# Perceiver layer: context cross-attention, decayed gated self-attention, quantized feed-forward network

A Trainium2 kernel in Tile, and a series of changes to it. Each change is traced through the code, then its result is given.

The kernel computes one layer for 128 latent rows that attend to 12544 context rows, taken as 49 pairs of 128-row blocks. A prologue projects the queries and folds the key weights into seven operands per column half, each split into a high and a low `F32R` part; `scores` then forms the score blocks with seven products on TensorE, keeps a running maximum and spills the blocks to DRAM. The weighing loop runs 196 steps: it reloads scores, applies the exponential on ScalarE, splits the result and accumulates eight PSUM banks `pu`, while VectorE adds up `lsum`. Value and output projections, the decayed self-attention and a feed-forward part with rounded weights follow. Semaphores and slots come from the tile framework, and pools are opened and closed as stacks on two sides of SBUF.

## The inputs

The reference program's inputs, by name, type and shape:

~~~text
x: float32 [1, 128, 512]
ctx_2048: float32 [1, 12544, 512]
L0_xattn_Wq: float32 [512, 2048]
L0_xattn_Wk: float32 [512, 2048]
L0_xattn_Wv: float32 [512, 2048]
L0_xattn_Wo: float32 [2048, 512]
L0_attn_log_decay: float32 [16]
L0_attn_Wq: float32 [512, 512]
L0_attn_Wk: float32 [512, 512]
L0_attn_Wv: float32 [512, 512]
L0_attn_Wo: float32 [512, 512]
L0_attn_Wg1: float32 [512, 32]
L0_attn_Wg2: float32 [32, 512]
L0_attn_norm_w: float32 [512]
L0_ffn_w1: float32 [2048, 512]
L0_ffn_b1: float32 [2048]
L0_ffn_ln_g: float32 [2048]
L0_ffn_ln_b: float32 [2048]
L0_ffn_w2: float32 [512, 2048]
L0_ffn_b2: float32 [512]
~~~

## The kernel

This version passes the check below.

~~~python
from contextlib import ExitStack
import concourse.bass as bass
import concourse.tile as tile
from concourse import bass_isa, mybir
from concourse.masks import make_identity
from concourse._compat import with_exitstack
F32 = mybir.dt.float32
F32R = mybir.dt.float32r
BF16 = mybir.dt.bfloat16
I32 = mybir.dt.int32
AF = mybir.ActivationFunctionType
ALU = mybir.AluOpType
AX = mybir.AxisListType
P = 128
D = 512
NC = D // P
H = 16
HD = 128
LHD = D // H
G = 4
NG = H // G
S = 12544
NP = S // (2 * P)
FF = 2048
NF = FF // P
EPS = 1e-5
MAGIC = 12582912.0
@with_exitstack
def tile_perceiver_layer(
    ctx: ExitStack,
    tc: tile.TileContext,
    x: bass.AP,
    c: bass.AP,
    cT: bass.AP,
    x_wq: bass.AP,
    x_wkT: bass.AP,
    x_wv: bass.AP,
    x_wo: bass.AP,
    log_decay: bass.AP,
    a_wq: bass.AP,
    a_wk: bass.AP,
    a_wv: bass.AP,
    a_wo: bass.AP,
    a_wg1: bass.AP,
    a_wg2: bass.AP,
    a_norm_w: bass.AP,
    w1T: bass.AP,
    b1: bass.AP,
    ln_g: bass.AP,
    ln_b: bass.AP,
    w2T: bass.AP,
    b2: bass.AP,
    out: bass.AP,
):
    nc = tc.nc
    PSUM = bass.MemoryType.PSUM
    const = ctx.enter_context(tc.tile_pool(name="const", bufs=1))
    small = ctx.enter_context(tc.tile_pool(name="small", bufs=8))
    dram = ctx.enter_context(tc.tile_pool(name="dram", bufs=1, space=bass.MemoryType.DRAM))
    x0 = const.tile([P, D], F32, name="x0")
    nc.sync.dma_start(out=x0, in_=x)
    x1 = const.tile([P, D], F32, name="x1")
    ident = const.tile([P, P], F32, name="ident")
    make_identity(nc, ident)
    def col(name):
        return small.tile([P, 1], F32, tag="col_" + name, name=name)
    def row_rsqrt(src, mult=1.0):
        t = small.tile(list(src.shape), F32, tag="rsq", name="rsq")
        nc.vector.tensor_scalar(t, src, mult, EPS, ALU.mult, ALU.add)
        nc.scalar.activation(t, t, AF.Sqrt)
        r = small.tile(list(src.shape), F32, tag="rsr", name="rsr")
        nc.vector.reciprocal(r, t)
        return r
    def layernorm(dst, src, width):
        n = width // 512
        st = small.tile([P, n, 6], F32, tag="bn", name="bn")
        for i in range(n):
            nc.vector.bn_stats(out=st[:, i, :], in_=src[:, i * 512 : (i + 1) * 512])
        mv = small.tile([P, 2], F32, tag="mv", name="mv")
        nc.vector.bn_aggr(out=mv, in_=st)
        r = row_rsqrt(mv[:, 1:2])
        nc.vector.tensor_scalar(dst, src, mv[:, 0:1], r, ALU.subtract, ALU.mult)
    sc_d = [[dram.tile([P, 2, 1024], F32, name=f"sc{i}_{f}") for f in range(2)] for i in range(NP)]
    S1, S2, S3, S4, A11, A12, A22, A21 = range(8)
    B11, B21, B22, T1, T2, T3, T4 = range(7)
    att = ExitStack()
    ctp = att.enter_context(tc.tile_pool(name="ct", bufs=2))
    kqx = ExitStack()
    kqp = kqx.enter_context(tc.tile_pool(name="kq", bufs=1, side="right"))
    kqh = [[kqp.tile([P, 2, 512], F32R, name=f"kqh{f}_{s}") for s in range(7)] for f in range(2)]
    kql = [[kqp.tile([P, 2, 512], F32R, name=f"kql{f}_{s}") for s in range(7)] for f in range(2)]
    def load_ct(i):
        raw = ctp.tile([P, 8, 2, P], F32, tag="raw", name="ctr", bufs=1)
        nc.sync.dma_start(out=raw[:, A11:, :, :], in_=cT[i])
        return raw
    def split_ct(raw):
        r = lambda s: raw[:, s, :, :]
        nc.vector.tensor_tensor(r(S1), r(A21), r(A22), ALU.add)
        nc.vector.tensor_tensor(r(S3), r(A11), r(A21), ALU.subtract)
        nc.vector.tensor_tensor(r(S2), r(S1), r(A11), ALU.subtract)
        nc.vector.tensor_tensor(r(S4), r(A12), r(S2), ALU.subtract)
        hi = ctp.tile([P, 7, 2, P], F32R, tag="hi", name="cth")
        lo = ctp.tile([P, 7, 2, P], F32R, tag="lo", name="ctl")
        nc.scalar.copy(hi, raw[:, :7, :, :])
        nc.vector.tensor_tensor(lo, raw[:, :7, :, :], hi, ALU.subtract)
        return hi, lo
    with tc.tile_pool(name="pro", bufs=3) as pro, tc.tile_pool(name="pro1", bufs=1) as pro1, tc.tile_pool(
        name="ps_pro", bufs=2, space=PSUM
    ) as ps_pro:
        def load_w(h2):
            hs = slice(h2 * 256, (h2 + 1) * 256)
            wq = pro.tile([P, NC, 256], F32, tag="wq", name="wq")
            nc.sync.dma_start(out=wq, in_=x_wq[:, hs].rearrange("(c p) e -> p c e", p=P))
            wk = pro.tile([P, 2, D], F32, tag="wk", name="wk")
            nc.sync.dma_start(out=wk, in_=x_wkT[hs, :].rearrange("(h p) d -> p h d", p=P))
            return wq, wk
        ws = [load_w(h2) for h2 in range(3)]
        raw0 = load_ct(0)
        xn = pro.tile([P, D], F32, tag="qT", name="xn", bufs=2)
        layernorm(xn, x0, D)
        xnT = pro1.tile([P, NC, P], F32, name="xnT")
        pt = ps_pro.tile([P, NC, P], F32, tag="q", name="pt")
        for i in range(NC):
            nc.tensor.transpose(pt[:, i, :], xn[:, i * P : (i + 1) * P], ident)
        nc.vector.tensor_copy(xnT, pt)
        def project_q(wq):
            pq = ps_pro.tile([P, 2, P], F32, tag="q", name="pq")
            for j in range(2):
                for cc in range(NC):
                    nc.tensor.matmul(
                        pq[:, j, :],
                        lhsT=wq[:, cc, j * HD : (j + 1) * HD],
                        rhs=xnT[:, cc, :],
                        start=(cc == 0),
                        stop=(cc == NC - 1),
                    )
            qT = pro.tile([P, 2, P], F32, tag="qT", name="qT", bufs=2)
            nc.scalar.mul(qT, pq, HD**-0.5)
            return qT
        def project_k(h2, wk, qT, rawb):
            pk = ps_pro.tile([P, 2, 2, 256], F32, tag="k", name="pk")
            for cc in range(NC):
                for j in range(2):
                    nc.tensor.matmul(
                        pk[:, cc // 2, cc % 2, j * P : (j + 1) * P],
                        lhsT=wk[:, j, cc * P : (cc + 1) * P],
                        rhs=qT[:, j, :],
                        start=True,
                        stop=True,
                    )
            g, o = h2 // 2 % 2, h2 % 2 * 256
            nc.scalar.copy(rawb[:, :, g, :, o : o + 256], pk)
        def operands(f, rawb):
            b11, b12, b21, b22 = (rawb[:, a, b, :, :] for a in range(2) for b in range(2))
            def put(s, v):
                hi, lo = kqh[f][s], kql[f][s]
                nc.scalar.copy(hi, v)
                nc.vector.tensor_tensor(lo, v, hi, ALU.subtract)
            put(B11, b11)
            t1 = ctp.tile([P, 2, 512], F32, tag="hi", name="t1")
            nc.vector.tensor_tensor(t1, b12, b11, ALU.subtract)
            t2 = ctp.tile([P, 2, 512], F32, tag="lo", name="t2")
            nc.vector.tensor_tensor(t2, b22, t1, ALU.subtract)
            put(T2, t2)
            nc.vector.tensor_tensor(t2, b21, t2, ALU.subtract)
            put(T1, t1)
            nc.vector.tensor_tensor(t1, b22, b12, ALU.subtract)
            put(T3, t1)
            put(B21, b21)
            put(T4, t2)
            put(B22, b22)
        qT = project_q(ws[0][0])
        for h2 in range(8):
            if h2 + 3 < 8:
                ws.append(load_w(h2 + 3))
            nxt = project_q(ws[h2 + 1][0]) if h2 + 1 < 8 else None
            if h2 % 4 == 0:
                rawb = pro1.tile([P, 2, 2, 2, 512], F32, tag="rawb", name="rawb")
            project_k(h2, ws[h2][1], qT, rawb)
            qT = nxt
            if h2 % 4 == 3:
                operands(h2 // 4, rawb)
            if h2 == 3:
                cur = split_ct(raw0)
    mbp = att.enter_context(tc.tile_pool(name="mb", bufs=1))
    mb = [mbp.tile([P, 1024], F32, name=f"mb{f}") for f in range(2)]
    iop = att.enter_context(tc.tile_pool(name="io", bufs=3))
    p1 = ExitStack()
    mxp = p1.enter_context(tc.tile_pool(name="mx", bufs=1))
    mx = [mxp.tile([P, 1024], F32, name=f"mx{f}") for f in range(2)]
    tmp = p1.enter_context(tc.tile_pool(name="tmp", bufs=1))
    psx = ExitStack()
    ps_s = psx.enter_context(tc.tile_pool(name="ps_s", bufs=8, space=PSUM))
    def scores(i, f, hi, lo):
        def product(ps, a, b, first):
            n = 0
            for cc in range(2):
                for lt, rt in ((lo, kqh), (hi, kql), (hi, kqh)):
                    nc.tensor.matmul(
                        ps, lhsT=lt[:, a, cc, :], rhs=rt[f][b][:, cc, :], start=(first and n == 0), stop=(n == 5),
                        skip_group_check=True,
                    )
                    n += 1
            return ps
        def bank():
            return ps_s.tile([P, 512], F32, tag="s", name="ps")
        so = iop.tile([P, 2, 1024], F32, tag="io", name="so")
        c11, c12, c21, c22 = (so[:, j, b * 512 : (b + 1) * 512] for j in range(2) for b in range(2))
        p1s = tmp.tile([P, 512], F32, tag="p1", name="p1s")
        u2 = tmp.tile([P, 512], F32, tag="u2", name="u2")
        u3 = tmp.tile([P, 512], F32, tag="u3", name="u3")
        p1 = product(bank(), A11, B11, True)
        nc.scalar.copy(p1s, p1)
        p6 = product(bank(), S2, T2, True)
        nc.vector.tensor_tensor(u2, p6, p1s, ALU.add)
        p7 = product(bank(), S3, T3, True)
        nc.vector.tensor_tensor(u3, p7, u2, ALU.add)
        p5 = product(bank(), S1, T1, True)
        nc.vector.tensor_tensor(c22, p5, u3, ALU.add)
        p4 = product(bank(), A22, T4, True)
        nc.vector.tensor_tensor(c21, p4, u3, ALU.add)
        product(p1, A12, B21, False)
        nc.scalar.copy(c11, p1)
        product(p5, S4, B22, False)
        def finish():
            nc.vector.tensor_tensor(c12, p5, u2, ALU.add)
            if i == 0:
                nc.vector.tensor_tensor(mx[f], so[:, 0, :], so[:, 1, :], ALU.max)
            else:
                for j in range(2):
                    nc.vector.tensor_tensor(mx[f], mx[f], so[:, j, :], ALU.max)
            nc.sync.dma_start(out=sc_d[i][f], in_=so)
        return finish
    units = [(i, f) for i in range(NP - 2) for f in range(2)]
    units += [(i, f) for f in range(2) for i in (NP - 2, NP - 1)]
    cts = {0: cur}
    last = None
    for i, f in units:
        if i + 1 not in cts and i + 1 < NP:
            raw = load_ct(i + 1)
        last = scores(i, f, *cts[i])
        if (i, f) != units[-1]:
            last()
        if i + 1 not in cts and i + 1 < NP and (f == 1 or i == NP - 2):
            cts[i + 1] = split_ct(raw)
        if (i, f) == (NP - 1, 0):
            nc.gpsimd.partition_all_reduce(mb[0], mx[0], P, bass_isa.ReduceOp.max)
    kqx.close()
    prx = ExitStack()
    prp = prx.enter_context(tc.tile_pool(name="pr", bufs=2, side="right", reuse_waits="tile"))
    seq = tc.keep_in_program_order
    def load_pair(i, f):
        si = iop.tile([P, 2, 1024], F32, tag="io", name="si")
        nc.sync.dma_start(out=si, in_=sc_d[i][f])
        raw = ctp.tile([P, 2, D], F32, tag="raw", name="cr", bufs=1)
        nc.sync.dma_start(out=raw, in_=c[i])
        return si, raw
    def split_pair(raw):
        hi = ctp.tile([P, 2, D], F32R, tag="hi", name="ch")
        lo = ctp.tile([P, 2, D], F32R, tag="lo", name="cl")
        seq(nc.scalar.copy(hi, raw))
        seq(nc.vector.tensor_tensor(lo, raw, hi, ALU.subtract))
        return hi, lo
    def soften(si, j, f):
        s = si[:, j, :]
        seq(nc.vector.tensor_tensor(s, s, mb[f], ALU.subtract))
        seq(nc.scalar.activation(s, s, AF.Exp))
        ph = prp.tile([P, 1024], F32R, tag="ph", name="ph", bufs=3)
        seq(nc.scalar.copy(ph, s))
        return s, ph
    def split(pr, ph):
        pl = prp.tile([P, 1024], F32R, tag="pl", name="pl", bufs=2)
        seq(nc.vector.tensor_tensor(pl, pr, ph, ALU.subtract))
        return pl
    def weigh(pu, j, ch, cl, ph, pl, first, last):
        for b in range(2):
            for cc in range(NC):
                cs = slice(cc * P, (cc + 1) * P)
                bs = slice(b * 512, (b + 1) * 512)
                for n, (lt, rt) in enumerate(((cl, ph), (ch, pl), (ch, ph))):
                    nc.tensor.matmul(
                        pu[b][cc], lhsT=lt[:, j, cs], rhs=rt[:, bs], start=(first and n == 0), stop=(last and n == 2)
                    )
    steps = [(f, i, j) for f in range(2) for i in range(NP) for j in range(2)]
    pairs, halves, soft, low = {}, {}, {}, {}
    def prefetch(k):
        if k < len(steps):
            f, i, j = steps[k]
            if j == 0:
                pairs[f, i] = load_pair(i, f)
    def start(k):
        if k < len(steps):
            f, i, j = steps[k]
            soft[k] = soften(pairs[f, i][0], j, f)
    def cut(k):
        if k < len(steps):
            f, i, j = steps[k]
            if j == 0:
                halves[f, i] = split_pair(pairs[f, i][1])
    def low_part(k):
        if k < len(steps):
            low[k] = split(*soft[k])
    def total(k):
        if k < len(steps):
            f, i, j = steps[k]
            if i == 0 and j == 0:
                seq(nc.vector.tensor_copy(lsum[f], soft[k][0]))
            else:
                seq(nc.vector.tensor_tensor(lsum[f], lsum[f], soft[k][0], ALU.add))
    prefetch(0)
    start(0)
    cut(0)
    last()
    psx.close()
    nc.gpsimd.partition_all_reduce(mb[1], mx[1], P, bass_isa.ReduceOp.max)
    p1.close()
    keep = ExitStack()
    keepp = keep.enter_context(tc.tile_pool(name="keep", bufs=1, reuse_waits="tile"))
    uT = [keepp.tile([P, NC, 1024], F32, name=f"uT{f}") for f in range(2)]
    lsum = [keepp.tile([P, 1024], F32, name=f"lsum{f}") for f in range(2)]
    rl = [keepp.tile([P, 1024], F32, name=f"rl{f}") for f in range(2)]
    with tc.tile_pool(name="ps_u", bufs=1, space=PSUM, reuse_waits="tile") as ps_u:
        low_part(0)
        start(1)
        total(0)
        prefetch(2)
        for k, (f, i, j) in enumerate(steps):
            first, last = i == 0 and j == 0, i == NP - 1 and j == 1
            if first:
                pu = [[ps_u.tile([P, 512], F32, name=f"pu{b}_{cc}") for cc in range(NC)] for b in range(2)]
            if k > 0 and first:
                for b in range(2):
                    for cc in range(NC):
                        dst = uT[f - 1][:, cc, b * 512 : (b + 1) * 512]
                        if cc % 2 == 0:
                            seq(nc.vector.tensor_copy(dst, old[b][cc]))
                        else:
                            seq(nc.scalar.copy(dst, old[b][cc]))
                nc.gpsimd.partition_all_reduce(rl[f - 1], lsum[f - 1], P, bass_isa.ReduceOp.add)
            low_part(k + 1)
            start(k + 2)
            cut(k + 2)
            total(k + 1)
            prefetch(k + 3)
            weigh(pu, j, *halves[f, i], soft.pop(k)[1], low.pop(k), first, last)
            old = pu
            if i == 2 and j == 0 and f == 1:
                nc.vector.reciprocal(rl[0], rl[0])
        for b in range(2):
            for cc in range(NC):
                dst = uT[1][:, cc, b * 512 : (b + 1) * 512]
                if cc % 2 == 0:
                    nc.vector.tensor_copy(dst, old[b][cc])
                else:
                    nc.scalar.copy(dst, old[b][cc])
        nc.gpsimd.partition_all_reduce(rl[1], lsum[1], P, bass_isa.ReduceOp.add)
    nc.vector.reciprocal(rl[1], rl[1])
    prx.close()
    wpool = ctx.enter_context(tc.tile_pool(name="w", bufs=4, side="right"))
    ps_s = ctx.enter_context(tc.tile_pool(name="ps_o", bufs=1, space=PSUM))
    ps_t = ctx.enter_context(tc.tile_pool(name="ps_t", bufs=2, space=PSUM))
    ps_v = ctx.enter_context(tc.tile_pool(name="ps_v", bufs=2, space=PSUM))
    ps_m = ctx.enter_context(tc.tile_pool(name="ps_m", bufs=2, space=PSUM))
    def by_cols(w, g):
        t = wpool.tile([P, NC, 512], F32, tag="w", name="w")
        nc.sync.dma_start(out=t, in_=w[:, g * 512 : (g + 1) * 512].rearrange("(c p) e -> p c e", p=P))
        return t
    def by_rows(w, g):
        t = wpool.tile([P, 4, D], F32, tag="w", name="w")
        nc.sync.dma_start(out=t, in_=w[g * 512 : (g + 1) * 512, :].rearrange("(h p) d -> p h d", p=P))
        return t
    def transpose_into(dst, src, n):
        for i0 in range(0, n, 4):
            k = min(4, n - i0)
            pt = ps_t.tile([P, 4, P], F32, tag="t", name="pt")
            for i in range(k):
                nc.tensor.transpose(pt[:, i, :], src[:, (i0 + i) * P : (i0 + i + 1) * P], ident)
            if (i0 // 4) % 2 == 0:
                nc.vector.tensor_copy(dst[:, i0 : i0 + k, :], pt[:, :k, :])
            else:
                nc.scalar.copy(dst[:, i0 : i0 + k, :], pt[:, :k, :])
    po = ps_s.tile([P, 2, 512], F32, tag="s", name="po")
    with tc.tile_pool(name="heads", bufs=2) as heads:
        cTs = {}
        def values(g):
            f, b = g // 2, g % 2
            wv = by_cols(x_wv, g)
            pc = ps_m.tile([P, G, P], F32, tag="m", name="pc")
            for j in range(G):
                for cc in range(NC):
                    nc.tensor.matmul(
                        pc[:, j, :],
                        lhsT=wv[:, cc, j * HD : (j + 1) * HD],
                        rhs=uT[f][:, cc, b * 512 + j * P : b * 512 + (j + 1) * P],
                        start=(cc == 0),
                        stop=(cc == NC - 1),
                    )
            cTs[g] = heads.tile([P, G, P], F32, tag="cT", name="cTg")
            nc.vector.tensor_tensor(
                cTs[g].rearrange("p a b -> p (a b)"), pc.rearrange("p a b -> p (a b)"),
                rl[f][:, b * 512 : (b + 1) * 512], ALU.mult,
            )
        def outs(g):
            wo = by_rows(x_wo, g)
            for j in range(G):
                h = g * G + j
                nc.tensor.matmul(po[:, 0, :], lhsT=cTs[g][:, j, :], rhs=wo[:, j, :], start=(h == 0), stop=(h == H - 1))
        for g in range(NG + 1):
            if g < NG:
                values(g)
            if g > 0:
                outs(g - 1)
    nc.vector.tensor_tensor(x1, po[:, 0, :], x0, ALU.add)
    keep.close()
    att.close()
    post = ctx.enter_context(tc.tile_pool(name="post", bufs=1))
    a_w = [by_rows(w, 0) for w in (a_wq, a_wk, a_wv, a_wo)]
    wg1 = post.tile([P, NC, P], F32, name="wg1")
    nc.gpsimd.memset(wg1, 0.0)
    nc.sync.dma_start(out=wg1[:, :, :LHD], in_=a_wg1.rearrange("(c p) k -> p c k", p=P))
    wg2 = post.tile([P, D], F32, name="wg2")
    nc.gpsimd.memset(wg2, 0.0)
    nc.sync.dma_start(out=wg2[:LHD, :], in_=a_wg2)
    ld = post.tile([P, H], F32, name="ld")
    nc.sync.dma_start(out=ld, in_=log_decay.partition_broadcast(P))
    w1 = [post.tile([P, FF], F32, name=f"w1_{i}") for i in range(NC)]
    for i in range(NC):
        nc.sync.dma_start(out=w1[i], in_=w1T[i * P : (i + 1) * P, :])
    w2 = [post.tile([P, 4, D], F32, name=f"w2_{i}") for i in range(4)]
    for i in range(4):
        nc.sync.dma_start(out=w2[i], in_=w2T[i * 512 : (i + 1) * 512, :].rearrange("(f p) d -> p f d", p=P))
    rows = {}
    rpool = ctx.enter_context(tc.tile_pool(name="rows", bufs=1))
    for name, ap, n in (("nw", a_norm_w, D), ("b2", b2, D), ("b1", b1, FF), ("lg", ln_g, FF), ("lb", ln_b, FF)):
        rows[name] = rpool.tile([P, n], F32, name="row_" + name)
        nc.sync.dma_start(out=rows[name], in_=ap.partition_broadcast(P))
    di = post.tile([P, P], I32, name="di")
    nc.gpsimd.iota(di, pattern=[[1, P]], base=0, channel_multiplier=-1)
    df = post.tile([P, P], F32, name="df")
    nc.vector.tensor_copy(df, di)
    nc.vector.tensor_scalar_max(df, df, 0.0)
    decay = post.tile([P, H, P], F32, tag="decay_h", name="decay")
    for h in range(H):
        nc.scalar.activation(decay[:, h, :], df, AF.Exp, scale=ld[:, h : h + 1])
    nc.gpsimd.affine_select(
        out=decay, in_=decay, pattern=[[0, H], [1, P]], compare_op=ALU.is_ge, fill=0.0, base=0, channel_multiplier=-1
    )
    work = ctx.enter_context(tc.tile_pool(name="work", bufs=1, side="right"))
    ones = post.tile([P, P], F32, name="ones")
    nc.gpsimd.memset(ones, 1.0)
    def weight_quant(tiles, engine, name):
        parts = post.tile([P, 2, 2], F32, name=name + "_parts")
        for i, t in enumerate(tiles):
            nc.vector.tensor_reduce(
                parts[:, i // 2, i % 2 : i % 2 + 1], t, AX.XY if len(t.shape) == 3 else AX.X, ALU.add,
                apply_absolute_value=True,
            )
        part = post.tile([P, 2], F32, name=name + "_part")
        nc.vector.tensor_reduce(part, parts, AX.X, ALU.add)
        pt = ps_v.tile([P, 2], F32, tag="v", name="pt")
        nc.tensor.matmul(pt, lhsT=ones, rhs=part, start=True, stop=True)
        m = post.tile([P, 1], F32, name=name + "_m")
        nc.vector.tensor_reduce(m, pt, AX.X, ALU.add)
        nc.vector.tensor_scalar(m, m, 1.0 / (FF * D), EPS, ALU.mult, ALU.max)
        s = post.tile([P, 1], F32, name=name + "_s")
        nc.vector.reciprocal(s, m)
        for t in tiles:
            engine.tensor_scalar(t, t, s, MAGIC, ALU.mult, ALU.add)
            engine.tensor_scalar(t, t, MAGIC + 1.0, MAGIC - 1.0, ALU.min, ALU.max)
            engine.tensor_scalar(t, t, -MAGIC, 1.0, ALU.add, ALU.mult)
        return m
    m1 = weight_quant(w1, nc.vector, "wq1")
    m2 = weight_quant(w2, nc.gpsimd, "wq2")
    wq, wk, wv, wo = a_w
    xa = work.tile([P, D], F32, tag="xa", name="xa")
    layernorm(xa, x1, D)
    xaT = work.tile([P, NC, P], F32, tag="xaT", name="xaT")
    transpose_into(xaT, xa, NC)
    def project_T(w):
        pp = ps_m.tile([P, NC, P], F32, tag="m", name="pp")
        for e in range(NC):
            for cc in range(NC):
                nc.tensor.matmul(
                    pp[:, e, :],
                    lhsT=w[:, cc, e * P : (e + 1) * P],
                    rhs=xaT[:, cc, :],
                    start=(cc == 0),
                    stop=(cc == NC - 1),
                )
        return pp
    def project(lhsT, w, n):
        pp = ps_v.tile([P, D], F32, tag="v", name="pp")
        for i in range(n):
            nc.tensor.matmul(pp, lhsT=lhsT[:, i, :], rhs=w[:, i, :], start=(i == 0), stop=(i == n - 1))
        return pp
    qd = post.tile([P, NC, 4, P], F32, name="qd")
    nc.gpsimd.memset(qd, 0.0)
    pq = project_T(wq)
    for r in range(4):
        rr = slice(r * LHD, (r + 1) * LHD)
        nc.scalar.activation(qd[rr, :, r, :], pq[rr, :, :], AF.Silu)
    kT = work.tile([P, NC, P], F32, tag="kT", name="kT")
    nc.scalar.activation(kT, project_T(wk), AF.Silu)
    v = work.tile([P, D], F32, tag="v", name="v")
    nc.scalar.activation(v, project(xaT, wv, NC), AF.Silu)
    pg = ps_m.tile([P, P], F32, tag="m", name="pg")
    for cc in range(NC):
        nc.tensor.matmul(pg, lhsT=wg1[:, cc, :], rhs=xaT[:, cc, :], start=(cc == 0), stop=(cc == NC - 1))
    g1T = work.tile([P, P], F32, tag="g1T", name="g1T")
    nc.vector.tensor_copy(g1T, pg)
    pgate = ps_v.tile([P, D], F32, tag="v", name="pgate")
    nc.tensor.matmul(pgate, lhsT=g1T, rhs=wg2, start=True, stop=True)
    gate = work.tile([P, D], F32, tag="gate", name="gate")
    nc.scalar.activation(gate, pgate, AF.Sigmoid)
    po2 = ps_s.tile([P, 2, 512], F32, tag="s", name="po2")
    for e in range(NC):
        psc = ps_m.tile([P, 4, P], F32, tag="m", name="psc")
        nc.tensor.matmul(psc, lhsT=kT[:, e, :], rhs=qd[:, e, :, :], start=True, stop=True)
        sc = work.tile([P, 4, P], F32, tag="sc", name="sc", bufs=2)
        nc.vector.tensor_tensor(sc, psc, decay[:, 4 * e : 4 * e + 4, :], ALU.mult)
        for r in range(4):
            cs = slice((4 * e + r) * LHD, (4 * e + r + 1) * LHD)
            nc.tensor.matmul(po2[:, 0, cs], lhsT=sc[:, r, :], rhs=v[:, cs], start=True, stop=True)
    og = work.tile([P, D], F32, tag="og", name="og")
    nc.vector.tensor_tensor(og, po2[:, 0, :], gate, ALU.mult)
    sq = work.tile([P, D], F32, tag="sq", name="sq")
    nc.vector.tensor_tensor(sq, og, og, ALU.mult)
    ss = small.tile([P, H], F32, tag="ss", name="ss")
    nc.vector.tensor_reduce(ss, sq.rearrange("p (h e) -> p h e", h=H), AX.X, ALU.add)
    rg = row_rsqrt(ss, 1.0 / LHD)
    ogh = og.rearrange("p (h e) -> p h e", h=H)
    nc.vector.tensor_tensor(ogh, ogh, rg.unsqueeze(2).broadcast_to([P, H, LHD]), ALU.mult)
    nc.vector.tensor_tensor(og, og, rows["nw"], ALU.mult)
    ogT = work.tile([P, NC, P], F32, tag="ogT", name="ogT")
    transpose_into(ogT, og, NC)
    x2 = post.tile([P, D], F32, name="x2")
    nc.vector.tensor_tensor(x2, project(ogT, wo, NC), x1, ALU.add)
    def rms_quant(y, width, m, name):
        sq = work.tile([P, width], F32, tag="hT", name="qsq")
        sm = col("sm")
        nc.scalar.activation(sq, y, AF.Square, accum_out=sm)
        r = row_rsqrt(sm, 1.0 / width)
        nc.vector.tensor_scalar_mul(y, y, r)
        am = col("am")
        nc.vector.tensor_reduce(am, y, AX.X, ALU.max, apply_absolute_value=True)
        nc.vector.tensor_scalar_max(am, am, EPS)
        s = col("s")
        nc.vector.reciprocal(s, am)
        nc.vector.tensor_scalar_mul(s, s, 127.0)
        nc.vector.tensor_scalar(y, y, s, MAGIC, ALU.mult, ALU.add)
        nc.vector.tensor_scalar(y, y, MAGIC + 127.0, MAGIC - 128.0, ALU.min, ALU.max)
        nc.vector.tensor_scalar_add(y, y, -MAGIC)
        dq = col("dq")
        nc.vector.tensor_scalar(dq, am, m, 1.0 / 127.0, ALU.mult, ALU.mult)
        return dq
    xf = work.tile([P, D], F32, tag="xa", name="xf")
    layernorm(xf, x2, D)
    dq1 = rms_quant(xf, D, m1, "q1")
    xfT = work.tile([P, NC, P], F32, tag="xaT", name="xfT")
    transpose_into(xfT, xf, NC)
    hb = post.tile([P, FF], F32, tag="decay_h", name="hb")
    for f in range(4):
        fs = slice(f * 512, (f + 1) * 512)
        ph = ps_m.tile([P, 512], F32, tag="m", name="ph")
        for cc in range(NC):
            nc.tensor.matmul(ph, lhsT=xfT[:, cc, :], rhs=w1[cc][:, fs], start=(cc == 0), stop=(cc == NC - 1))
        nc.vector.scalar_tensor_tensor(hb[:, fs], ph, dq1, rows["b1"][:, fs], ALU.mult, ALU.add)
        nc.scalar.activation(hb[:, fs], hb[:, fs], AF.Silu)
        nc.scalar.activation(hb[:, fs], hb[:, fs], AF.Gelu)
    layernorm(hb, hb, FF)
    nc.vector.tensor_tensor(hb, hb, rows["lg"], ALU.mult)
    nc.vector.tensor_tensor(hb, hb, rows["lb"], ALU.add)
    dq2 = rms_quant(hb, FF, m2, "q2")
    hT = work.tile([P, NF, P], F32, tag="hT", name="hT")
    transpose_into(hT, hb, NF)
    py = ps_v.tile([P, D], F32, tag="v", name="py")
    for f in range(NF):
        nc.tensor.matmul(py, lhsT=hT[:, f, :], rhs=w2[f // 4][:, f % 4, :], start=(f == 0), stop=(f == NF - 1))
    y = work.tile([P, D], F32, tag="y", name="y")
    nc.vector.scalar_tensor_tensor(y, py, dq2, rows["b2"], ALU.mult, ALU.add)
    nc.vector.tensor_tensor(y, y, x2, ALU.add)
    nc.sync.dma_start(out=out, in_=y)
def kernel(
    x, ctx_2048, L0_xattn_Wq, L0_xattn_Wk, L0_xattn_Wv, L0_xattn_Wo, L0_attn_log_decay, L0_attn_Wq, L0_attn_Wk,
    L0_attn_Wv, L0_attn_Wo, L0_attn_Wg1, L0_attn_Wg2, L0_attn_norm_w, L0_ffn_w1, L0_ffn_b1, L0_ffn_ln_g,
    L0_ffn_ln_b, L0_ffn_w2, L0_ffn_b2,
):
    import numpy as np
    import concourse.bacc as bacc
    from concourse.bass_utils import run_bass_kernel_spmd
    context = np.asarray(ctx_2048)[0].reshape(NP, P, 2, NC, P)
    given = {
        "x": np.asarray(x)[0],
        "c": context.reshape(NP, P, 2, D),
        "cT": context.transpose(0, 4, 2, 3, 1).reshape(NP, P, 4, 2, P)[:, :, [0, 1, 3, 2]],
        "x_wq": L0_xattn_Wq,
        "x_wkT": np.asarray(L0_xattn_Wk).T,
        "x_wv": L0_xattn_Wv,
        "x_wo": L0_xattn_Wo,
        "log_decay": L0_attn_log_decay,
        "a_wq": L0_attn_Wq,
        "a_wk": L0_attn_Wk,
        "a_wv": L0_attn_Wv,
        "a_wo": L0_attn_Wo,
        "a_wg1": L0_attn_Wg1,
        "a_wg2": L0_attn_Wg2,
        "a_norm_w": L0_attn_norm_w,
        "w1T": np.asarray(L0_ffn_w1).T,
        "b1": L0_ffn_b1,
        "ln_g": L0_ffn_ln_g,
        "ln_b": L0_ffn_ln_b,
        "w2T": np.asarray(L0_ffn_w2).T,
        "b2": L0_ffn_b2,
    }
    nc = bacc.Bacc("TRN2", target_bir_lowering=False, num_devices=1)
    arrays, args = {}, []
    for name, a in given.items():
        a = np.ascontiguousarray(a)
        arrays[f"in_{name}_dram"] = a
        args.append(nc.dram_tensor(f"in_{name}_dram", a.shape, mybir.dt.from_np(a.dtype), kind="ExternalInput").ap())
    args.append(nc.dram_tensor("out_0_dram", (P, D), F32, kind="ExternalOutput").ap())
    with tile.TileContext(nc) as tc:
        tile_perceiver_layer(tc, *args)
    r = run_bass_kernel_spmd(nc, [arrays], core_ids=[0])
    return r.results[0]["out_0_dram"].reshape(1, P, D)
~~~

## The check

Each version is built for the chip and then run in the instruction-level simulator with its race detector on. The run must end, and the outputs must be finite and agree with the reference within bounds. A version can fail by a data race (a PSUM bank conflict among them), a semaphore race, a deadlock, NaN or inf, wrong values, a read of memory that it has not written, or a refusal by the build. The simulator fills memory that was never written with NaN and refuses most reads of bytes that still belong to an earlier tile. Tile gives a tile its slot at its first write; tiles of one tag take their slots in the order in which the code first writes them, while other ready work may be reordered; a deadlock over slots is found when the kernel is built.

## Change 1, to the kernel above

~~~diff
--- before.py
+++ after.py
@@ -619,7 +619,7 @@
         arrays[f"in_{name}_dram"] = a
         args.append(nc.dram_tensor(f"in_{name}_dram", a.shape, mybir.dt.from_np(a.dtype), kind="ExternalInput").ap())
     args.append(nc.dram_tensor("out_0_dram", (P, D), F32, kind="ExternalOutput").ap())
-    with tile.TileContext(nc) as tc:
+    with tile.TileContext(nc, linearize=True) as tc:
         tile_perceiver_layer(tc, *args)
     r = run_bass_kernel_spmd(nc, [arrays], core_ids=[0])
     return r.results[0]["out_0_dram"].reshape(1, P, D)
~~~

The change passes `linearize=True` to `tile.TileContext`, so that the kernel's instructions are scheduled in the order in which the code writes them. Two things are to be checked: whether the slot each `load_w(h2 + 3)` takes for `wq` and `wk` has its last reader earlier in program order, and whether the second set of `pu` banks is first written after the copies of `old` in that order.

`load_w` writes `wq` and then `wk`, each a tag of `pro` with `bufs=3`, and `ws = [load_w(h2) for h2 in range(3)]` fills all three slots of both. At h2 = 0 the loop first runs `ws.append(load_w(h2 + 3))`. The fourth `wq` needs the slot of `ws[0][0]`, whose only reader is `qT = project_q(ws[0][0])`, ahead of the loop, so that slot comes free. The fourth `wk` needs the slot of `ws[0][1]`, whose readers are the matmuls of `project_k(h2, ws[h2][1], qT, rawb)`, later in the same trip.

In code order the DMA into the fourth `wk` goes before those matmuls. It waits for one of 3 slots; all 3 are held by the `wk` tiles of h2 = 0, 1 and 2; the first is released only after `project_k` at h2 = 0; and that call stands behind the waiting DMA. The circle is closed, and the build finds it.

For `pu`, the copies of `old` stand before `weigh` in the same trip, so that order is right, but scheduling never gets there.

Verdict: it deadlocks.

Result: the version deadlocked.

~~~text
DeadlockException: Deadlock detected!
Tile wk_257 (needed by I-258, InstDMACopy from kernel.py::115) is waiting for a slot of tag 'wk' (without tag= or offset=, a tile's tag is its name) of pool 'pro' (bufs=3); all of that tag's slots are held by wk_214, wk_218, wk_222.
If the tiles on a line above must be live at the same time, raise bufs= for their tag or give some of them another tag.
  line 622, in kernel: with tile.TileContext(nc, linearize=True) as tc:
~~~

## Change 2, to the kernel above

~~~diff
--- before.py
+++ after.py
@@ -157,9 +157,9 @@
                 nc.scalar.copy(hi, v)
                 nc.vector.tensor_tensor(lo, v, hi, ALU.subtract)
             put(B11, b11)
-            t1 = ctp.tile([P, 2, 512], F32, tag="hi", name="t1")
+            t1 = pro1.tile([P, 2, 512], F32, tag="t1", name="t1")
             nc.vector.tensor_tensor(t1, b12, b11, ALU.subtract)
-            t2 = ctp.tile([P, 2, 512], F32, tag="lo", name="t2")
+            t2 = pro1.tile([P, 2, 512], F32, tag="t2", name="t2")
             nc.vector.tensor_tensor(t2, b22, t1, ALU.subtract)
             put(T2, t2)
             nc.vector.tensor_tensor(t2, b21, t2, ALU.subtract)
@@ -248,29 +248,27 @@
     kqx.close()
     prx = ExitStack()
     prp = prx.enter_context(tc.tile_pool(name="pr", bufs=2, side="right", reuse_waits="tile"))
-    seq = tc.keep_in_program_order
     def load_pair(i, f):
         si = iop.tile([P, 2, 1024], F32, tag="io", name="si")
         nc.sync.dma_start(out=si, in_=sc_d[i][f])
         raw = ctp.tile([P, 2, D], F32, tag="raw", name="cr", bufs=1)
         nc.sync.dma_start(out=raw, in_=c[i])
-        return si, raw
-    def split_pair(raw):
         hi = ctp.tile([P, 2, D], F32R, tag="hi", name="ch")
         lo = ctp.tile([P, 2, D], F32R, tag="lo", name="cl")
-        seq(nc.scalar.copy(hi, raw))
-        seq(nc.vector.tensor_tensor(lo, raw, hi, ALU.subtract))
-        return hi, lo
+        return si, hi, lo, raw
+    def split_pair(si, hi, lo, raw):
+        nc.scalar.copy(hi, raw)
+        nc.vector.tensor_tensor(lo, raw, hi, ALU.subtract)
     def soften(si, j, f):
         s = si[:, j, :]
-        seq(nc.vector.tensor_tensor(s, s, mb[f], ALU.subtract))
-        seq(nc.scalar.activation(s, s, AF.Exp))
-        ph = prp.tile([P, 1024], F32R, tag="ph", name="ph", bufs=3)
-        seq(nc.scalar.copy(ph, s))
+        nc.vector.tensor_tensor(s, s, mb[f], ALU.subtract)
+        nc.scalar.activation(s, s, AF.Exp)
+        ph = prp.tile([P, 1024], F32R, tag="ph", name="ph")
+        nc.scalar.copy(ph, s)
         return s, ph
     def split(pr, ph):
-        pl = prp.tile([P, 1024], F32R, tag="pl", name="pl", bufs=2)
-        seq(nc.vector.tensor_tensor(pl, pr, ph, ALU.subtract))
+        pl = prp.tile([P, 1024], F32R, tag="pl", name="pl")
+        nc.vector.tensor_tensor(pl, pr, ph, ALU.subtract)
         return pl
     def weigh(pu, j, ch, cl, ph, pl, first, last):
         for b in range(2):
@@ -282,7 +280,7 @@
                         pu[b][cc], lhsT=lt[:, j, cs], rhs=rt[:, bs], start=(first and n == 0), stop=(last and n == 2)
                     )
     steps = [(f, i, j) for f in range(2) for i in range(NP) for j in range(2)]
-    pairs, halves, soft, low = {}, {}, {}, {}
+    pairs, soft = {}, {}
     def prefetch(k):
         if k < len(steps):
             f, i, j = steps[k]
@@ -291,69 +289,45 @@
     def start(k):
         if k < len(steps):
             f, i, j = steps[k]
+            if j == 0:
+                split_pair(*pairs[f, i])
             soft[k] = soften(pairs[f, i][0], j, f)
-    def cut(k):
-        if k < len(steps):
-            f, i, j = steps[k]
-            if j == 0:
-                halves[f, i] = split_pair(pairs[f, i][1])
-    def low_part(k):
-        if k < len(steps):
-            low[k] = split(*soft[k])
-    def total(k):
-        if k < len(steps):
-            f, i, j = steps[k]
-            if i == 0 and j == 0:
-                seq(nc.vector.tensor_copy(lsum[f], soft[k][0]))
-            else:
-                seq(nc.vector.tensor_tensor(lsum[f], lsum[f], soft[k][0], ALU.add))
     prefetch(0)
     start(0)
-    cut(0)
     last()
     psx.close()
     nc.gpsimd.partition_all_reduce(mb[1], mx[1], P, bass_isa.ReduceOp.max)
     p1.close()
     keep = ExitStack()
-    keepp = keep.enter_context(tc.tile_pool(name="keep", bufs=1, reuse_waits="tile"))
+    keepp = keep.enter_context(tc.tile_pool(name="keep", bufs=1))
     uT = [keepp.tile([P, NC, 1024], F32, name=f"uT{f}") for f in range(2)]
     lsum = [keepp.tile([P, 1024], F32, name=f"lsum{f}") for f in range(2)]
     rl = [keepp.tile([P, 1024], F32, name=f"rl{f}") for f in range(2)]
     with tc.tile_pool(name="ps_u", bufs=1, space=PSUM, reuse_waits="tile") as ps_u:
-        low_part(0)
-        start(1)
-        total(0)
         prefetch(2)
         for k, (f, i, j) in enumerate(steps):
             first, last = i == 0 and j == 0, i == NP - 1 and j == 1
+            pr, ph = soft.pop(k)
+            pl = split(pr, ph)
+            start(k + 1)
+            prefetch(k + 3)
             if first:
                 pu = [[ps_u.tile([P, 512], F32, name=f"pu{b}_{cc}") for cc in range(NC)] for b in range(2)]
-            if k > 0 and first:
+                nc.vector.tensor_copy(lsum[f], pr)
+            else:
+                nc.vector.tensor_tensor(lsum[f], lsum[f], pr, ALU.add)
+            weigh(pu, j, pairs[f, i][1], pairs[f, i][2], ph, pl, first, last)
+            if last:
                 for b in range(2):
                     for cc in range(NC):
-                        dst = uT[f - 1][:, cc, b * 512 : (b + 1) * 512]
+                        dst = uT[f][:, cc, b * 512 : (b + 1) * 512]
                         if cc % 2 == 0:
-                            seq(nc.vector.tensor_copy(dst, old[b][cc]))
+                            nc.vector.tensor_copy(dst, pu[b][cc])
                         else:
-                            seq(nc.scalar.copy(dst, old[b][cc]))
-                nc.gpsimd.partition_all_reduce(rl[f - 1], lsum[f - 1], P, bass_isa.ReduceOp.add)
-            low_part(k + 1)
-            start(k + 2)
-            cut(k + 2)
-            total(k + 1)
-            prefetch(k + 3)
-            weigh(pu, j, *halves[f, i], soft.pop(k)[1], low.pop(k), first, last)
-            old = pu
+                            nc.scalar.copy(dst, pu[b][cc])
+                nc.gpsimd.partition_all_reduce(rl[f], lsum[f], P, bass_isa.ReduceOp.add)
             if i == 2 and j == 0 and f == 1:
                 nc.vector.reciprocal(rl[0], rl[0])
-        for b in range(2):
-            for cc in range(NC):
-                dst = uT[1][:, cc, b * 512 : (b + 1) * 512]
-                if cc % 2 == 0:
-                    nc.vector.tensor_copy(dst, old[b][cc])
-                else:
-                    nc.scalar.copy(dst, old[b][cc])
-        nc.gpsimd.partition_all_reduce(rl[1], lsum[1], P, bass_isa.ReduceOp.add)
     nc.vector.reciprocal(rl[1], rl[1])
     prx.close()
     wpool = ctx.enter_context(tc.tile_pool(name="w", bufs=4, side="right"))
~~~

The change moves `t1` and `t2` from `ctp` to tags of their own in `pro1`, and rewrites the weighing loop without `seq`, with two `ph` slots and a one-step lookahead. Two things are to be checked: whether `const`, `small`, `ct`, `kq`, `pro` and the larger `pro1` fit together in a partition, and whether `start(k + 1)` finds a `ph` slot while `weigh` still needs the current one.

Per partition, `const` holds `x0` and `x1` at 2 KiB and `ident` at 0.5, so 4.5 KiB. `small` has eight slots for each of nine tags, 448 bytes per set with tiles padded to 32 bytes, so 3.5. `ct` holds one `raw` of 8 KiB and two slots each of `hi` and `lo` at 7, so 36. `kq` holds 28 tiles of 4 KiB, so 112. `pro` holds three `wq` and three `wk` of 4 KiB and two `qT` slots of 2, so 28. That is 184 KiB.

`pro1` holds `xnT` at 2 KiB and `rawb` at 16, and `t1` and `t2` now add 4 each: 26 KiB. All six pools are open together, 210 KiB in all. The Trainium skill's page "SBUF — State Buffer" leaves about 208 KiB, so `pro1` finds about 24 KiB and the build refuses it.

The `ph` place holds: step k has one slot, and `start(k + 1)` takes the other, last read by `weigh` of step k − 1, earlier in the code. The refusal comes before any slot is scheduled.

Verdict: the build refuses it.

Result: the version was refused by the build.

~~~text
ValueError: Not enough space for pool "pro1" with 26 kb per partition, max_allocated=0 in MemoryType.SB. There was 23.84375 kb per partition left
  Pool allocated at kernel.py:107
  line 597, in kernel: tile_perceiver_layer(tc, *args)
~~~

## Change 3, to the kernel above

~~~diff
--- before.py
+++ after.py
@@ -248,29 +248,27 @@
     kqx.close()
     prx = ExitStack()
     prp = prx.enter_context(tc.tile_pool(name="pr", bufs=2, side="right", reuse_waits="tile"))
-    seq = tc.keep_in_program_order
     def load_pair(i, f):
         si = iop.tile([P, 2, 1024], F32, tag="io", name="si")
         nc.sync.dma_start(out=si, in_=sc_d[i][f])
         raw = ctp.tile([P, 2, D], F32, tag="raw", name="cr", bufs=1)
         nc.sync.dma_start(out=raw, in_=c[i])
-        return si, raw
-    def split_pair(raw):
         hi = ctp.tile([P, 2, D], F32R, tag="hi", name="ch")
         lo = ctp.tile([P, 2, D], F32R, tag="lo", name="cl")
-        seq(nc.scalar.copy(hi, raw))
-        seq(nc.vector.tensor_tensor(lo, raw, hi, ALU.subtract))
-        return hi, lo
+        return si, hi, lo, raw
+    def split_pair(si, hi, lo, raw):
+        nc.scalar.copy(hi, raw)
+        nc.vector.tensor_tensor(lo, raw, hi, ALU.subtract)
     def soften(si, j, f):
         s = si[:, j, :]
-        seq(nc.vector.tensor_tensor(s, s, mb[f], ALU.subtract))
-        seq(nc.scalar.activation(s, s, AF.Exp))
-        ph = prp.tile([P, 1024], F32R, tag="ph", name="ph", bufs=3)
-        seq(nc.scalar.copy(ph, s))
+        nc.vector.tensor_tensor(s, s, mb[f], ALU.subtract)
+        nc.scalar.activation(s, s, AF.Exp)
+        ph = prp.tile([P, 1024], F32R, tag="ph", name="ph")
+        nc.scalar.copy(ph, s)
         return s, ph
     def split(pr, ph):
-        pl = prp.tile([P, 1024], F32R, tag="pl", name="pl", bufs=2)
-        seq(nc.vector.tensor_tensor(pl, pr, ph, ALU.subtract))
+        pl = prp.tile([P, 1024], F32R, tag="pl", name="pl")
+        nc.vector.tensor_tensor(pl, pr, ph, ALU.subtract)
         return pl
     def weigh(pu, j, ch, cl, ph, pl, first, last):
         for b in range(2):
@@ -282,7 +280,7 @@
                         pu[b][cc], lhsT=lt[:, j, cs], rhs=rt[:, bs], start=(first and n == 0), stop=(last and n == 2)
                     )
     steps = [(f, i, j) for f in range(2) for i in range(NP) for j in range(2)]
-    pairs, halves, soft, low = {}, {}, {}, {}
+    pairs, soft = {}, {}
     def prefetch(k):
         if k < len(steps):
             f, i, j = steps[k]
@@ -291,69 +289,45 @@
     def start(k):
         if k < len(steps):
             f, i, j = steps[k]
+            if j == 0:
+                split_pair(*pairs[f, i])
             soft[k] = soften(pairs[f, i][0], j, f)
-    def cut(k):
-        if k < len(steps):
-            f, i, j = steps[k]
-            if j == 0:
-                halves[f, i] = split_pair(pairs[f, i][1])
-    def low_part(k):
-        if k < len(steps):
-            low[k] = split(*soft[k])
-    def total(k):
-        if k < len(steps):
-            f, i, j = steps[k]
-            if i == 0 and j == 0:
-                seq(nc.vector.tensor_copy(lsum[f], soft[k][0]))
-            else:
-                seq(nc.vector.tensor_tensor(lsum[f], lsum[f], soft[k][0], ALU.add))
     prefetch(0)
     start(0)
-    cut(0)
     last()
     psx.close()
     nc.gpsimd.partition_all_reduce(mb[1], mx[1], P, bass_isa.ReduceOp.max)
     p1.close()
     keep = ExitStack()
-    keepp = keep.enter_context(tc.tile_pool(name="keep", bufs=1, reuse_waits="tile"))
+    keepp = keep.enter_context(tc.tile_pool(name="keep", bufs=1))
     uT = [keepp.tile([P, NC, 1024], F32, name=f"uT{f}") for f in range(2)]
     lsum = [keepp.tile([P, 1024], F32, name=f"lsum{f}") for f in range(2)]
     rl = [keepp.tile([P, 1024], F32, name=f"rl{f}") for f in range(2)]
     with tc.tile_pool(name="ps_u", bufs=1, space=PSUM, reuse_waits="tile") as ps_u:
-        low_part(0)
-        start(1)
-        total(0)
         prefetch(2)
         for k, (f, i, j) in enumerate(steps):
             first, last = i == 0 and j == 0, i == NP - 1 and j == 1
+            pr, ph = soft.pop(k)
+            pl = split(pr, ph)
+            start(k + 1)
+            prefetch(k + 3)
             if first:
                 pu = [[ps_u.tile([P, 512], F32, name=f"pu{b}_{cc}") for cc in range(NC)] for b in range(2)]
-            if k > 0 and first:
+                nc.vector.tensor_copy(lsum[f], pr)
+            else:
+                nc.vector.tensor_tensor(lsum[f], lsum[f], pr, ALU.add)
+            weigh(pu, j, pairs[f, i][1], pairs[f, i][2], ph, pl, first, last)
+            if last:
                 for b in range(2):
                     for cc in range(NC):
-                        dst = uT[f - 1][:, cc, b * 512 : (b + 1) * 512]
+                        dst = uT[f][:, cc, b * 512 : (b + 1) * 512]
                         if cc % 2 == 0:
-                            seq(nc.vector.tensor_copy(dst, old[b][cc]))
+                            nc.vector.tensor_copy(dst, pu[b][cc])
                         else:
-                            seq(nc.scalar.copy(dst, old[b][cc]))
-                nc.gpsimd.partition_all_reduce(rl[f - 1], lsum[f - 1], P, bass_isa.ReduceOp.add)
-            low_part(k + 1)
-            start(k + 2)
-            cut(k + 2)
-            total(k + 1)
-            prefetch(k + 3)
-            weigh(pu, j, *halves[f, i], soft.pop(k)[1], low.pop(k), first, last)
-            old = pu
+                            nc.scalar.copy(dst, pu[b][cc])
+                nc.gpsimd.partition_all_reduce(rl[f], lsum[f], P, bass_isa.ReduceOp.add)
             if i == 2 and j == 0 and f == 1:
                 nc.vector.reciprocal(rl[0], rl[0])
-        for b in range(2):
-            for cc in range(NC):
-                dst = uT[1][:, cc, b * 512 : (b + 1) * 512]
-                if cc % 2 == 0:
-                    nc.vector.tensor_copy(dst, old[b][cc])
-                else:
-                    nc.scalar.copy(dst, old[b][cc])
-        nc.gpsimd.partition_all_reduce(rl[1], lsum[1], P, bass_isa.ReduceOp.add)
     nc.vector.reciprocal(rl[1], rl[1])
     prx.close()
     wpool = ctx.enter_context(tc.tile_pool(name="w", bufs=4, side="right"))
~~~

The change drops `seq`, starts each step's softening one step ahead, gives `ph` two slots, and copies `pu` to `uT` right after a half's last `weigh`. Two things are to be checked: whether `hi` and `lo`, created in `load_pair` but first written in `split_pair`, get slots no pending `weigh` reads, and whether each `ph` and `pl` slot is released before its next first write.

`load_pair` only calls `ctp.tile` for `hi` and `lo`; their first writes are in `split_pair`, reached from `start(0)` or `start(k + 1)` when `j == 0`. Each tag has 2 slots. When trip k splits pair p, the slots hold pairs p − 1 and p − 2, or at the beginning the last `cth` and `ctl` tiles. Pair p − 2 was last read by `weigh` of trip k − 2, and the `cth` tiles by matmuls of `scores`, all earlier in the code. The single `raw` slot is read by that split before `prefetch(k + 3)` refills it.

`ph` of step k + 1 takes the slot of step k − 1, read by `split` and `weigh` of trip k − 1. `pl` of step k takes the slot of step k − 2, read by `weigh` of trip k − 2. Every awaited release stands ahead of its waiter, so no circle forms.

The eight `pu` tiles fill all 8 banks. The copies into `uT[0]` come at trip 97, and the next first matmul into those banks at trip 98.

Verdict: it passes the check.

Result: the version passed the check.

## Change 4, to the kernel above

~~~diff
--- before.py
+++ after.py
@@ -82,13 +82,15 @@
         nc.vector.tensor_scalar(dst, src, mv[:, 0:1], r, ALU.subtract, ALU.mult)
     sc_d = [[dram.tile([P, 2, 1024], F32, name=f"sc{i}_{f}") for f in range(2)] for i in range(NP)]
     S1, S2, S3, S4, A11, A12, A22, A21 = range(8)
-    B11, B21, B22, T1, T2, T3, T4 = range(7)
+    B11, T2, T3, T1, T4, B21, B22 = range(7)
     att = ExitStack()
     ctp = att.enter_context(tc.tile_pool(name="ct", bufs=2))
     kqx = ExitStack()
-    kqp = kqx.enter_context(tc.tile_pool(name="kq", bufs=1, side="right"))
-    kqh = [[kqp.tile([P, 2, 512], F32R, name=f"kqh{f}_{s}") for s in range(7)] for f in range(2)]
-    kql = [[kqp.tile([P, 2, 512], F32R, name=f"kql{f}_{s}") for s in range(7)] for f in range(2)]
+    kqh, kql = [None, None], [None, None]
+    for f in (1, 0):
+        kqp = kqx.enter_context(tc.tile_pool(name=f"kq{f}", bufs=1, side="right"))
+        kqh[f] = [kqp.tile([P, 2, 512], F32R, name=f"kqh{f}_{s}") for s in range(7)]
+        kql[f] = [kqp.tile([P, 2, 512], F32R, name=f"kql{f}_{s}") for s in range(7)]
     def load_ct(i):
         raw = ctp.tile([P, 8, 2, P], F32, tag="raw", name="ctr", bufs=1)
         nc.sync.dma_start(out=raw[:, A11:, :, :], in_=cT[i])
~~~

The change renumbers the operand constants `B11` to `T4` and splits the `kq` pool into `kq1` and `kq0`, opened in that order on the right side. Two things are to be checked: whether `operands` and `scores` still name the same product operands through the renumbered `kqh` and `kql`, and whether `ph` and `pl` in `prp` wait for the last matmuls reading the bytes they reuse.

`operands` writes through seven `put` calls, from `put(B11, b11)` to `put(B22, b22)`, and `scores` reads `rt[f][b]` by the same seven names, as in `product(bank(), S2, T2, True)`. The names take 0 to 6, each once; `S1` to `A21` and the slices of `raw` have their own numbering. The loop over `(1, 0)` fills `kqh[f]` and `kql[f]` by f with 7 tiles each, every one under its own name. The index written is therefore the index read, and two pools of 14 × 4 KiB take the same 112 KiB.

`prp` has three `ph` and two `pl` slots of 4 KiB, 20 KiB. It opens on the right after `kqx.close()`, where `kq1` was opened first, so it lies on bytes of `kq1`. Their last readers are the matmuls of `scores(NP - 1, 1)`, ending with `product(p5, S4, B22, False)`. `start(0)`, which first writes `ph`, stands after them, and a tile's release depends on all its accessors. Those matmuls wait for `cts`, the operands, 5 of 8 `ps_s` banks and the reads of `p1` into `p1s` and of `p5` into `c22`; all of that stands before `start(0)` in the code and takes nothing from `prp`, so the wait ends.

Verdict: it passes the check.

Result: the version passed the check.

## Change 5, on top of change 3

~~~diff
--- before.py
+++ after.py
@@ -83,8 +83,7 @@
     sc_d = [[dram.tile([P, 2, 1024], F32, name=f"sc{i}_{f}") for f in range(2)] for i in range(NP)]
     S1, S2, S3, S4, A11, A12, A22, A21 = range(8)
     B11, B21, B22, T1, T2, T3, T4 = range(7)
-    att = ExitStack()
-    ctp = att.enter_context(tc.tile_pool(name="ct", bufs=2))
+    ctp = ctx.enter_context(tc.tile_pool(name="ct", bufs=2))
     kqx = ExitStack()
     kqp = kqx.enter_context(tc.tile_pool(name="kq", bufs=1, side="right"))
     kqh = [[kqp.tile([P, 2, 512], F32R, name=f"kqh{f}_{s}") for s in range(7)] for f in range(2)]
@@ -182,9 +181,9 @@
                 operands(h2 // 4, rawb)
             if h2 == 3:
                 cur = split_ct(raw0)
-    mbp = att.enter_context(tc.tile_pool(name="mb", bufs=1))
+    mbp = ctx.enter_context(tc.tile_pool(name="mb", bufs=1))
     mb = [mbp.tile([P, 1024], F32, name=f"mb{f}") for f in range(2)]
-    iop = att.enter_context(tc.tile_pool(name="io", bufs=3))
+    iop = ctx.enter_context(tc.tile_pool(name="io", bufs=3))
     p1 = ExitStack()
     mxp = p1.enter_context(tc.tile_pool(name="mx", bufs=1))
     mx = [mxp.tile([P, 1024], F32, name=f"mx{f}") for f in range(2)]
@@ -386,7 +385,6 @@
                 outs(g - 1)
     nc.vector.tensor_tensor(x1, po[:, 0, :], x0, ALU.add)
     keep.close()
-    att.close()
     post = ctx.enter_context(tc.tile_pool(name="post", bufs=1))
     a_w = [by_rows(w, 0) for w in (a_wq, a_wk, a_wv, a_wo)]
     wg1 = post.tile([P, NC, P], F32, name="wg1")
~~~

The change enters the pools `ct`, `mb` and `io` on `ctx` instead of `att` and removes `att.close()`, so they stay open to the kernel's end. Two things are to be checked: whether these pools fit in a partition together with `post`, `rows`, `work` and `w`, and whether `p1`, `keep` and the pools on `ctx` still close in the reverse of their opening order.

Per partition, `const` takes 4.5 KiB and `small` 3.5. `ct` takes 36: one `raw` of 8 and two each of `hi` and `lo` at 7. `mb` takes 8, and `io` three slots of 8, so 24. With these three left open, 76 KiB stay occupied. `w` on the right adds four slots of 8 KiB, reaching 108.

`post` holds `w1` and `w2` at 32 KiB each, `decay` and `qd` at 8 each, `wg1`, `wg2` and `x2` at 2 each, `di`, `df` and `ones` at 0.5 each, and about 0.3 of small tiles: 87.8 KiB. That makes 195.8 of the about 208 KiB that the Trainium skill's page "SBUF — State Buffer" leaves. `rows` needs 2 + 2 + 8 + 8 + 8 = 28 KiB and finds about 12, so the build refuses it. `work` opens later and would need still more.

The closing order holds: `p1` opens after `io` and closes before `keep` opens, `keep.close()` precedes `post`, and `ctx` closes its pools last, in reverse.

Verdict: the build refuses it.

Result: the version was refused by the build.

~~~text
ValueError: Not enough space for pool "rows" with 28 kb per partition, max_allocated=0 in MemoryType.SB. There was 12.03125 kb per partition left
  Pool allocated at kernel.py:405
  line 595, in kernel: tile_perceiver_layer(tc, *args)
~~~
